# A change to a kernel

A Trainium2 kernel in raw Bass. Each change is traced through the code before it is run; then its result is given, and at the end why.

## The inputs

The reference program's inputs, by name, type and shape:

~~~text
x: float32 [32, 32, 256]
ctx_768: float32 [32, 257, 192]
L0_xattn_Wq: float32 [256, 1024]
L0_xattn_Wk: float32 [192, 1024]
L0_xattn_Wv: float32 [192, 1024]
L0_xattn_Wo: float32 [1024, 256]
L0_xattn_bo: float32 [256]
L0_attn_W_qkv: float32 [256, 768]
L0_attn_b_qkv: float32 [768]
L0_attn_W_out: float32 [256, 256]
L0_attn_b_out: float32 [256]
L0_attn_rel_bias: float32 [513, 16]
L0_ffn_w_gate: float32 [704, 256]
L0_ffn_w_up: float32 [704, 256]
L0_ffn_w_down: float32 [256, 704]
L1_xattn_Wq: float32 [256, 256]
L1_xattn_bq: float32 [256]
L1_xattn_Wk: float32 [192, 256]
L1_xattn_bk: float32 [256]
L1_xattn_Wv: float32 [192, 256]
L1_xattn_bv: float32 [256]
L1_xattn_Wo: float32 [256, 256]
L1_xattn_bo: float32 [256]
L1_attn_Wq: float32 [256, 256]
L1_attn_Wk: float32 [256, 256]
L1_attn_Wv: float32 [256, 256]
L1_attn_gamma: float32 [1]
L1_ffn_W: float32 [256, 256]
L1_ffn_b: float32 [256]
L1_ffn_V_r: float32 [256, 32]
L1_ffn_C: float32 [256, 32]
L2_xattn_w_q: float32 [256, 1024]
L2_xattn_w_k: float32 [192, 1024]
L2_xattn_w_v: float32 [192, 1024]
L2_xattn_w_o: float32 [1024, 256]
L2_xattn_b_o: float32 [256]
L2_attn_key_w: float32 [256, 256]
L2_attn_key_b: float32 [256]
L2_attn_vq_w: float32 [512, 256]
L2_attn_out_w: float32 [256, 256]
L2_attn_out_b: float32 [256]
L2_ffn_gate_w: float32 [256, 8]
L2_ffn_gate_b: float32 [8]
L2_ffn_w1: float32 [8, 256, 1024]
L2_ffn_b1: float32 [8, 1024]
L2_ffn_w2: float32 [8, 1024, 256]
L2_ffn_b2: float32 [8, 256]
L3_xattn_ln1_g: float32 [256]
L3_xattn_ln1_b: float32 [256]
L3_xattn_ln2_g: float32 [192]
L3_xattn_ln2_b: float32 [192]
L3_xattn_Wq: float32 [256, 256]
L3_xattn_bq: float32 [256]
L3_xattn_Wk: float32 [192, 256]
L3_xattn_bk: float32 [256]
L3_xattn_Wv: float32 [192, 256]
L3_xattn_bv: float32 [256]
L3_xattn_Wo: float32 [256, 256]
L3_xattn_bo: float32 [256]
L3_attn_Wq: float32 [256, 256]
L3_attn_bq: float32 [256]
L3_attn_Wk: float32 [256, 256]
L3_attn_bk: float32 [256]
L3_attn_Wv: float32 [256, 256]
L3_attn_bv: float32 [256]
L3_attn_Wo: float32 [256, 256]
L3_attn_bo: float32 [256]
L3_ffn_Wg: float32 [256, 8]
L3_ffn_bg: float32 [8]
L3_ffn_W1: float32 [8, 256, 1024]
L3_ffn_b1: float32 [8, 1024]
L3_ffn_W2: float32 [8, 1024, 256]
L3_ffn_b2: float32 [8, 256]
~~~

## The kernel

This version passes the check below. Parts that the changes do not touch are left out, as marked.

~~~python
from contextlib import ExitStack
import numpy as np
import concourse.bass as bass
from concourse import mybir
ALU = mybir.AluOpType
ACT = mybir.ActivationFunctionType
F32 = mybir.dt.float32
F32R = mybir.dt.float32r
U32 = mybir.dt.uint32
BF16 = mybir.dt.bfloat16
AX = mybir.AxisListType
P = 128
BATCH, SEQ, D = 32, 32, 256
TOKENS = BATCH * SEQ
TILES = TOKENS // P
PER_TILE = P // SEQ
CD = D // P
HALF = 512
EPS = 1e-5
STAGES = list(range(12))
class Core:
    def __init__(self, nc, ctx, dram):
# ... lines 23 to 26 left out
        self.ident = ctx.enter_context(nc.sbuf_tensor("ident", [P, P], F32))
        self.ones = ctx.enter_context(nc.sbuf_tensor("ones", [1, HALF], F32))
        self.neghalf = ctx.enter_context(nc.sbuf_tensor("neghalf", [P, TILES], F32))
        self.bank = [ctx.enter_context(nc.psum_tensor(f"bank{i}", [P, 512], F32)) for i in range(8)]
class Stage:
    def __init__(self, core, ctx, name):
        self.core, self.ctx, self.name, self.sems = core, ctx, name, []
# ... lines 34 to 37 left out
    def sb(self, name, shape, dt=F32):
        return self.ctx.enter_context(self.core.nc.sbuf_tensor(f"{self.name}_{name}", shape, dt))
    def sem(self, name):
        self.sems.append(self.core.nc.alloc_semaphore(f"{self.name}_{name}"))
        return self.sems[-1]
class Chain:
    def __init__(self, eng, sem, start=0):
        self.eng, self.sem, self.n, self.start = eng, sem, 0, start
# ... lines 46 to 49 left out
class Norm:
    def __init__(self, st, twice=False):
        self.core, self.twice = st.core, twice
# ... lines 53 to 60 left out
        self.xn_ready = st.sem("ln_xn_ready")
        self.turned = st.sem("ln_turned")
        self.xnT_ready = st.sem("ln_xnT_ready")
    def dve(self, dve, meanwhile=None):
        nc, xn = self.core.nc, self.core.xn
        for n in range(2 if self.twice else 1):
            x = xn if n else self.core.x
            for t in range(TILES):
                if n:
                    dve.wait_ge(self.xn_ready, t + 1)
                nc.vector.bn_stats(self.stats[:, t, :], x[:, t, :]).then_inc(self.stats_done, 1)
            if n:
                dve.wait_ge(self.xn_ready, TILES)
# ... lines 74 to 79 left out
            for t in range(TILES):
                nc.vector.tensor_scalar(xn[:, t, :], x[:, t, :], self.mv[:, t, 0:1], self.rstd[:, t:t + 1],
                                        ALU.subtract, ALU.mult).then_inc(self.xn_ready, 1)
    def pool(self, pool, meanwhile=None):
        nc = self.core.nc
        for n in range(2 if self.twice else 1):
            pool.wait_ge(self.mv_ready, (n + 1) * TILES)
            if n:
                pool.wait_ge(self.xn_ready, TILES)
# ... lines 89 to 94 left out
    def pe(self, pe):
        core = self.core
        for t in range(TILES):
            pe.wait_ge(self.xn_ready, (TILES if self.twice else 0) + t + 1)
            for c in range(CD):
                last = core.nc.tensor.transpose(core.bank[2 * (t // 4) + c][:, (t % 4) * P:(t % 4 + 1) * P],
                                                core.xn[:, t, c * P:(c + 1) * P], core.ident[:, :])
            if t % 4 == 3:
                last.then_inc(self.turned, 1)
    def act(self, act):
        core = self.core
        for g in range(TILES // 4):
            act.wait_ge(self.turned, g + 1)
            for c in range(CD):
                core.nc.scalar.copy(core.xnT[:, c, g * HALF:(g + 1) * HALF],
                                    core.bank[2 * g + c][:, :]).then_inc(self.xnT_ready, 1)
def stage_low_rank(core):
    nc, d = core.nc, core.dram
    with ExitStack() as ctx:
        st = Stage(core, ctx, "lowrank")
        ln = Norm(st)
# ... lines 116 to 137 left out
        def _(pe):
# ... lines 139 to 146 left out
            for t in range(TILES):
# ... lines 148 to 152 left out
                tok = slice(t * P, (t + 1) * P)
# ... lines 154 to 156 left out
                nc.tensor.matmul(y, core.ones[:, 0:P], b[:, :], start=False, stop=True).then_inc(y_done, 1)
        @block.scalar
        def _(act):
            ln.act(act)
            for n in range(2):
                act.wait_ge(xv_done, n + 1)
                nc.scalar.copy(xvT[:, n * HALF:(n + 1) * HALF], core.bank[4 + n][0:R, :]).then_inc(xv_ready, 1)
# ... lines 164 to 170 left out
def stage_cross_attention(core, name, wq, wk, wv, wo, bo, biases, head_dim, clamp):
    nc, d = core.nc, core.dram
    HEADS, GROUP = 16, 4
    KV, CTX = d["ctx_768"].shape[1:]
    C1, C2 = P, CTX - P
    AUG = CTX + 1
    KE = KV + 1
    stacked = biases is None
    K2 = P if stacked else AUG - C1
    L2 = C2 if stacked else K2
    INNER = HEADS * head_dim
    QCH = INNER // P
    HPC = HEADS // QCH
    QM = QCH // 2
    SCALE = head_dim ** -0.5
    whole = head_dim % 32 == 0
    GROUPS = HEADS // GROUP
    CTX_LOADS = 3 if stacked else 2
    UNITS = PER_TILE * GROUPS
    RING = 4
    M_FILLS, OUT_FILLS = 1 + GROUPS, 3
    EXP, TURN, PV, SCALE_O, TURN_O = 1, 2, 3, 4, 5
    V_WHEN = [0, 1, 2, 3]
    V_STEP, WO_STEP = 5, 13
    with ExitStack() as ctx:
        st = Stage(core, ctx, name)
# ... lines 197 to 208 stand in the diff
        ctxT1 = st.sb("ctxT1", [P, 2, KV])
        ctxT2 = st.sb("ctxT2", [K2, 2, KV])
        ctxN = st.sb("ctxN", [P, PER_TILE, 2, AUG])
        ctxT1_p = [st.sb(f"ctxT1_{n}", [P, PER_TILE, KE], F32R) for n in ("hi", "lo")]
# ... lines 213 to 215 left out
        qT = st.sb("qT", [P, QCH, P])
        qk1 = [st.sb(f"qk1_{n}", [P, 2, PER_TILE, HEADS, SEQ], F32R) for n in ("hi", "lo")]
        if stacked:
            qk2_both = st.sb("qk2", [P, 2, PER_TILE, HEADS, SEQ], F32R)
            qk2 = [qk2_both[0:C2], qk2_both[C2:P]]
        else:
            qk2 = [st.sb(f"qk2_{n}", [K2, 2, PER_TILE, HEADS, SEQ], F32R)[:] for n in ("hi", "lo")]
        negmax = st.sb("negmax", [P, RING])
        clamped = st.sb("clamped", [P, 2, KV]) if clamp else None
        probs = st.sb("probs", [P, RING, KV])
# ... lines 226 to 237 stand in the diff
        qk_hi_ready = st.sem("qk_hi_ready")
        ctx_loaded = [st.sem(f"ctx_loaded{b}") for b in range(PER_TILE)]
        rows_loaded = [st.sem(f"rows_loaded{b}") for b in range(PER_TILE)]
        m0_filled, m0_free = st.sem("m0_filled"), st.sem("m0_free")
        m1_filled, m1_free = st.sem("m1_filled"), st.sem("m1_free")
        m2_filled, m2_free = st.sem("m2_filled"), st.sem("m2_free")
# ... lines 244 to 252 left out
        o_scaled = st.sem("o_scaled")
        o_turned = st.sem("o_turned")
        oT_ready = st.sem("oT_ready")
        banks = [b[:, :] for b in core.bank]
        SB, TB, OB, OT, M0, M1, M2 = banks[0:2], *banks[2:8]
# ... lines 258 to 265 left out
        def known(j, n):
            return isinstance(j, int) and j == n
        def wk_of(h, part):
            f = slice(part * P, (part + 1) * P)
            if whole:
                r = slice((h % HPC) * head_dim, (h % HPC + 1) * head_dim)
                return wk_s[r, h // HPC, f], qT[r, h // HPC, :]
            return wk_s[:, h, f], qT[:, h // HPC, :]
        def heads_of(g):
            return range(g // 2 * 8, g // 2 * 8 + 8)
        def qk_of(z, g, odd):
            hi_lo = [qk1[0][:], qk1[1][:]] if g % 2 == 0 else [qk2_both[:], qk2[1]] if stacked else qk2
            return [x[:, z, :, g // 2 * 8 + odd:g // 2 * 8 + 8:2, :] for x in hi_lo]
        def turned_heads(bank, g, lo=False):
            rows = slice(0, P) if g % 2 == 0 else slice(C2 if stacked and lo else 0, K2)
            return bank[rows, :].rearrange("p (j b q) -> p b j q", j=GROUP, q=SEQ)
        def steps_of(s, j):
            def at(lag):
                u = s - lag
                if u >= 0:
                    return None if known(j, TILES) else (j, u)
                return None if known(j, 0) else (j - 1, u + UNITS)
            return at
        @block.sync
        def _(sp):
            def load(i, b):
                n = bass.ds(i * PER_TILE + b, 1)
                T = d["ctxT"][n].rearrange("a c k -> c (a k)")
                sp.dma_start(ctxT1[:, b % 2, :], T[0:C1, :]).then_inc(ctx_loaded[b], 16)
                if stacked:
                    for r in range(2):
                        sp.dma_start(ctxT2[r * C2:(r + 1) * C2, b % 2, :], T[C1:CTX, :]).then_inc(ctx_loaded[b], 16)
                else:
                    sp.dma_start(ctxT2[:, b % 2, :], T[C1:AUG, :]).then_inc(ctx_loaded[b], 16)
            def load_rows(i, b):
                rows = d["ctxA"][bass.ds(i * PER_TILE + b, 1)]
                sp.dma_start(ctxN[:, b, :, :], rows[:, 0:2 * P, :].rearrange("a (c p) f -> p (a c) f", p=P)).then_inc(rows_loaded[b], 16)
                sp.dma_start(ctx_last[:, b, :], rows[:, 2 * P, :].rearrange("a f -> (a f)").partition_broadcast(P)).then_inc(rows_loaded[b], 16)
            sp.dma_start(wq_s[:, :, :], wq.rearrange("(c p) n -> p c n", p=P)).then_inc(wq_loaded, 16)
            if biases:
                sp.dma_start(bq_s[:, :], biases[0].rearrange("(a n) -> a n", a=1)).then_inc(wq_loaded, 16)
            sp.dma_start(wk_s[:, :, :], wk.rearrange("(c p) f -> p c f", p=P)).then_inc(wk_loaded, 16)
            for b in range(PER_TILE):
                if b >= 2:
                    sp.wait_ge(ctx_split, (b - 1) * 2)
# ... lines 311 to 321 stand in the diff
                    load(i, b)
                    sp.wait_ge(o_summed, (i - 1) * UNITS + GROUPS * (b + 1) + RING)
                    load_rows(i, b)
        @block.gpsimd
        def _(pool):
# ... lines 327 to 335 left out
                for n, (src, hi, lo) in enumerate(chunks):
                    pool.wait_ge(ctx_hi_ready, (i * PER_TILE + b) * 2 + n + 1)
                    nc.gpsimd.tensor_tensor(lo, src[0:lo.shape[0]], hi[0:lo.shape[0]], ALU.subtract).then_inc(ctx_split, 1)
# ... lines 339 to 344 stand in the diff
                    split(i, b)
        @block.tensor
        def _(pe):
            ln.pe(pe)
            pe.wait_ge(wq_loaded, 32 if biases else 16)
            pe.wait_ge(ln.xnT_ready, 2 * CD)
            def queries(j, m, chunks):
                bank, filled, free = [(M0, m0_filled, m0_free), (M1, m1_filled, m1_free)][m]
                for k in chunks:
# ... lines 354 to 356 left out
                    for c in range(CD):
                        mm = nc.tensor.matmul(bank[:, k * P:(k + 1) * P], wq_s[:, c, ch * P:(ch + 1) * P],
                                              core.xnT[:, c, bass.ds(j * P, P)], start=(c == 0), stop=(c == CD - 1 and not biases))
                    if biases:
                        mm = nc.tensor.matmul(bank[:, k * P:(k + 1) * P], bq_s[:, ch * P:(ch + 1) * P],
                                              core.ones[:, 0:P], start=False, stop=True)
                    if k == QM - 1:
                        mm.then_inc(filled, 1)
            def to_context(j, n):
                g, odd = divmod(n, 2)
# ... lines 367 to 370 left out
                pe.wait_ge(free, j * M_FILLS + 2 + g)
                for k in range(GROUP):
                    w, q = wk_of(heads_of(g)[2 * k + odd], g % 2)
                    mm = nc.tensor.matmul(bank[:, k * P:(k + 1) * P], w, q, start=True, stop=True)
                mm.then_inc(filled, 1)
            def scores(j, z, u):
                b, g = divmod(u, GROUPS)
                if u == 0:
                    pe.wait_ge(m0_free, (j + 1) * M_FILLS + 1)
                    pe.wait_ge(m1_free, (j + 1) * M_FILLS + 1)
                if g == 0:
                    pe.wait_ge(ctx_split, (j * PER_TILE + b + 1) * 2)
                pe.wait_ge(probs_ready, j * UNITS + u + 1)
                out = SB[u % 2][:, 0:KE]
                unit = lambda qk: qk[:, z, b, g * GROUP:(g + 1) * GROUP, :]
# ... lines 386 to 393 left out
            def turn_probs(j, u):
                pe.wait_ge(probs_ready, j * UNITS + u + 1 + 2)
                pe.wait_ge(probsT_ready, j * UNITS + u + 1)
                for c in range(2):
                    mm = nc.tensor.transpose(TB[:, c * P:(c + 1) * P], probs[:, u % RING, c * P:(c + 1) * P], core.ident[:, :])
                mm.then_inc(turned, 1)
            def probs_ctx(j, u):
                pe.wait_ge(probsT_ready, j * UNITS + u + 1 + 1)
                pe.wait_ge(o_summed, j * UNITS + u + RING)
                if u % GROUPS == 0:
                    pe.wait_ge(rows_loaded[u // GROUPS], (j + 1) * 32)
                for c in range(2):
                    mm = nc.tensor.matmul(OB[:, 0:AUG], probsT[:, u % RING, c * P:(c + 1) * P], ctxN[:, u // GROUPS, c, :],
                                          start=(c == 0), stop=(c == 1))
# ... lines 408 to 443 stand in the diff
                to_context(0, n)
            def tile(j, z):
                for s in range(UNITS):
                    at = steps_of(s, j)
                    ahead = not known(j, TILES - 1) and not known(j, TILES)
                    behind = not known(j, 0)
# ... lines 450 to 454 left out
                    if ahead and 4 <= s < 4 + 2 * GROUPS:
                        to_context(j + 1, s - 4)
                    if at(TURN):
                        turn_probs(*at(TURN))
                    if at(PV):
                        probs_ctx(*at(PV))
                    if behind and s - V_STEP in V_WHEN:
                        n = V_WHEN.index(s - V_STEP)
                        values(j - 1, n // 2, range(4 * n, 4 * n + 4))
                    if behind and WO_STEP <= s < WO_STEP + 2:
                        project(j - 1, s - WO_STEP, 2)
                    if at(TURN_O):
                        turn_out(*at(TURN_O))
            every_tile(pe, tile)
        @block.scalar
        def _(act):
# ... lines 471 to 474 left out
            act.sem_inc(o_scaled, RING)
            act.sem_inc(o_turned, RING)
            act.sem_inc(oT_ready, 2)
            def queries(j):
                act.wait_ge(m0_filled, j * M_FILLS + 1)
                nc.scalar.mul(qT[:, 0:QM, :], M0[:, 0:QM * P].rearrange("p (j n) -> p j n", n=P), SCALE).then_inc(m0_free, 1)
            def to_context(j, z, g, odd):
                bank, filled = [(M0, m0_filled), (M1, m1_filled)][odd]
                act.wait_ge(filled, j * M_FILLS + 2 + g)
                nc.scalar.copy(qk_of(z, g, odd)[0], turned_heads(bank, g)).then_inc(qk_hi_ready, 1)
            def exp(j, u):
                act.wait_ge(negmax_ready, j * UNITS + u + 1)
                act.wait_ge(o_summed, j * UNITS + u + 1)
                src = clamped[:, u % 2, :] if clamp else SB[u % 2][:, 0:KV]
# ... lines 489 to 505 stand in the diff
                    nc.scalar.activation(to, of, ACT.Identity, bias=bv_s[:, m:m + 1]).then_inc(m2_free, 1)
                else:
                    nc.scalar.copy(to, of).then_inc(m2_free, 1)
            queries(0)
            for n in range(2 * GROUPS):
                to_context(0, 0, n // 2, n % 2)
            def tile(j, z):
                for s in range(UNITS):
                    at = steps_of(s, j)
                    ahead = not known(j, TILES - 1) and not known(j, TILES)
                    behind = not known(j, 0)
                    if at(EXP):
                        exp(*at(EXP))
                    if at(SCALE_O):
                        scale_out(*at(SCALE_O))
                    if ahead and s == 1:
                        queries(j + 1)
                    if behind and s - V_STEP - 1 in (V_WHEN[1], V_WHEN[3]):
                        values(j - 1, V_WHEN.index(s - V_STEP - 1) // 2)
                    if ahead and 4 <= s < 4 + 2 * GROUPS:
                        to_context(j + 1, 1 - z, (s - 4) // 2, s % 2)
                    if at(TURN_O):
                        turned_out(*at(TURN_O))
            every_tile(act, tile)
        @block.vector
        def _(dve):
# ... lines 532 to 535 left out
            def queries(j):
                dve.wait_ge(m1_filled, j * M_FILLS + 1)
                nc.vector.tensor_scalar(qT[:, QM:QCH, :], M1[:, 0:QM * P].rearrange("p (j n) -> p j n", n=P), SCALE, None,
                                        ALU.mult).then_inc(m1_free, 1)
            def to_context(j, z, g, odd):
# ... lines 541 to 544 left out
                dve.wait_ge(qk_hi_ready, j * 2 * GROUPS + 2 * g + odd + 1)
# ... lines 546 to 548 left out
            def largest(j, u):
                dve.wait_ge(scores_done, j * UNITS + u + 1)
                src = SB[u % 2][:, 0:KV]
                if clamp:
                    nc.vector.tensor_scalar(clamped[:, u % 2, :], src, -clamp, clamp, ALU.max, ALU.min).then_inc(clamp_done, 1)
                    dve.wait_ge(clamp_done, j * UNITS + u + 1)
                    src = clamped[:, u % 2, :]
                nc.vector.tensor_reduce(negmax[:, u % RING:u % RING + 1], src, AX.X, ALU.max, negate=True).then_inc(negmax_ready, 1)
            def turned_probs(j, u):
                dve.wait_ge(turned, j * UNITS + u + 1)
                nc.vector.tensor_copy(probsT[:, u % RING, :], TB[:, 0:2 * P]).then_inc(probsT_ready, 1)
            def sum_out(j, u):
                dve.wait_ge(pv_done, j * UNITS + u + 1)
                dve.wait_ge(o_scaled, j * UNITS + u + 1)
                nc.vector.scalar_tensor_tensor(o_sum[:, u % RING, :], ctx_last[:, u // GROUPS, :], probs[:, u % RING, KV - 1:KV],
                                               OB[:, 0:AUG], ALU.mult, ALU.add).then_inc(o_summed, 1)
                dve.wait_ge(o_summed, j * UNITS + u + 1 + RING)
                nc.vector.reciprocal(rsum[:, u % RING:u % RING + 1], o_sum[:, u % RING, CTX:CTX + 1]).then_inc(rsum_ready, 1)
            def add(j):
                dve.wait_ge(m2_filled, (j + 1) * OUT_FILLS)
                xi = core.x[:, bass.ds(j, 1), :].rearrange("p a n -> p (a n)")
                nc.vector.tensor_tensor(xi, xi, M2[:, 0:D], ALU.add).then_inc(m2_free, 1)
            queries(0)
            for n in range(2 * GROUPS):
                to_context(0, 0, n // 2, n % 2)
            def tile(j, z):
                for s in range(UNITS):
                    at = steps_of(s, j)
                    ahead = not known(j, TILES - 1) and not known(j, TILES)
                    behind = not known(j, 0)
                    if ahead and 5 <= s < 5 + 2 * GROUPS:
# ... lines 580 to 583 left out
                        turned_probs(*at(TURN))
                    if at(PV):
                        sum_out(*at(PV))
                    if ahead and s == 3:
# ... lines 588 to 593 stand in the diff
    stage_cross_attention(core, "xattn0", d["L0_xattn_Wq"], d["L0_xattn_Wk_T"], d["L0_xattn_Wv"], d["L0_xattn_Wo"],
                          d["L0_xattn_bo"], None, 64, None)
def stage_xattn1(core):
    d = core.dram
# ... lines 598 to 603 left out
def stage_attn0(core):
    nc, d = core.nc, core.dram
    HEADS, HD = 16, 16
    HPC = P // HD
    SCALE = HD ** -0.5
    with ExitStack() as ctx:
        st = Stage(core, ctx, "attn0")
        ln = Norm(st)
# ... lines 612 to 615 left out
        bo = st.sb("bo", [1, D])
        rel = st.sb("rel", [P, HEADS, SEQ])
# ... lines 618 to 621 left out
        k_heads = st.sb("k_heads", [P, 2, CD, PER_TILE, HPC, SEQ])
        s_rel = st.sb("s_rel", [P, 2, HEADS, SEQ])
        s_max = st.sb("s_max", [P, 2, HEADS])
        s_sub = st.sb("s_sub", [P, 2, HEADS, SEQ])
        probs = st.sb("probs", [P, 2, HEADS, SEQ])
        probsT = st.sb("probsT", [P, 2, HEADS, P])
        rsum = st.sb("rsum", [P, 2, HEADS])
        psum = st.sb("psum", [P, 2, HEADS])
# ... lines 630 to 642 left out
        o_turned = st.sem("o_turned")
        oT_ready = st.sem("oT_ready")
# ... lines 645 to 647 left out
        bank = [b[:, :] for b in core.bank]
        LOADS = 7
        block = ctx.enter_context(nc.Block())
        def spread_keys(eng, t, c):
            k = kT[:, c, t * P:(t + 1) * P].rearrange("p (b k) -> p b k", b=PER_TILE).unsqueeze(2)
            m = head_of[:, :].unsqueeze(1).unsqueeze(3)
            full = [P, PER_TILE, HPC, SEQ]
            return eng.tensor_tensor(k_heads[:, t % 2, c], k.broadcast_to(full), m.broadcast_to(full), ALU.mult)
        @block.sync
        def _(sp):
# ... lines 658 to 661 left out
            sp.dma_start(bo[:, :], d["L0_attn_b_out"].rearrange("(a n) -> a n", a=1)).then_inc(loaded, 16)
# ... lines 663 to 675 left out
        def _(pe):
            ln.pe(pe)
            pe.wait_ge(loaded, 16 * LOADS)
            for n in range(2):
                pe.wait_ge(ln.xnT_ready, CD * (n + 1))
                for f in range(4):
# ... lines 682 to 693 left out
                    nc.tensor.matmul(out, core.ones[:, 0:P], bv[:, :], start=False, stop=True).then_inc(v_done, 1)
            pe.wait_ge(qk_ready, 8)
            pe.wait_ge(v_ready, 8)
            for s in range(TILES + 3):
                if s < TILES:
# ... lines 699 to 703 left out
                    for c in range(CD):
                        for b in range(PER_TILE):
                            q = qT[:, c, t * P + b * SEQ:t * P + (b + 1) * SEQ]
                            mm = nc.tensor.matmul(bank[t % 2][b * SEQ:(b + 1) * SEQ, c * D:(c + 1) * D], q, k_heads[:, t % 2, c, b],
# ... lines 708 to 718 left out
                if 2 <= s <= TILES + 1:
                    t = s - 2
                    pe.wait_ge(o_ready, t + 1)
                    if t >= 2:
                        pe.wait_ge(oT_ready, t - 1)
                    for c in range(CD):
                        mm = nc.tensor.transpose(bank[4 + t % 2][:, c * P:(c + 1) * P], o[:, t % 2, c * P:(c + 1) * P], core.ident[:, :])
                    mm.then_inc(o_turned, 1)
                if s >= 3:
                    t = s - 3
                    pe.wait_ge(oT_ready, t + 1)
# ... lines 730 to 734 left out
                    nc.tensor.matmul(y, core.ones[:, 0:P], bo[:, :], start=False, stop=True).then_inc(y_done, 1)
        @block.scalar
        def _(act):
            ln.act(act)
            for t in range(TILES):
                act.wait_ge(v_done, t + 1)
                nc.scalar.copy(v[:, t, :], bank[6 + t % 2][:, 0:D]).then_inc(v_ready, 1)
            for s in range(TILES + 2):
# ... lines 743 to 748 left out
                if s >= 2:
                    t = s - 2
                    act.wait_ge(o_turned, t + 1)
                    if t >= 2:
                        act.wait_ge(y_done, t - 1)
                    nc.scalar.copy(oT[:, t % 2], bank[4 + t % 2][:, 0:D].rearrange("p (c n) -> p c n", c=CD)).then_inc(oT_ready, 1)
        @block.vector
        def _(dve):
# ... lines 757 to 767 left out
            for s in range(TILES + 4):
# ... lines 769 to 773 left out
                if 1 <= s <= TILES:
# ... lines 775 to 788 left out
                    for b in range(PER_TILE):
                        r = slice(b * SEQ, (b + 1) * SEQ)
                        last = nc.vector.transpose(probsT[r, z, :, r], probs[r, z])
                    last.then_inc(probsT_ready, 1)
                if 2 <= s <= TILES + 1:
# ... lines 794 to 796 left out
                    if t >= 2:
                        dve.wait_ge(o_turned, t - 1)
                    nc.vector.tensor_tensor(o[:, z].rearrange("p (h e) -> p h e", h=HEADS),
                                            bank[2 + z][:, 0:D].rearrange("p (h e) -> p h e", h=HEADS),
                                            rsum[:, z].unsqueeze(2).broadcast_to([P, HEADS, HD]), ALU.mult).then_inc(o_ready, 1)
# ... lines 802 to 805 left out
def stage_one_head(core, name, wq, wk, wv, wo, b_qk, bv, bo, gamma):
    nc, d = core.nc, core.dram
    soft_theta = gamma is None
    with ExitStack() as ctx:
        st = Stage(core, ctx, name)
        ln = Norm(st)
# ... lines 812 to 819 left out
        rsum = st.sb("rsum", [P, TILES])
# ... lines 821 to 832 left out
        if soft_theta:
            wo_s, bo_s, bv_s, b_s = st.sb("wo", [P, CD, D]), st.sb("bo", [1, D]), st.sb("bv", [1, D]), st.sb("b", [P, 2 * CD])
# ... lines 835 to 837 left out
            tanh_ready, o_ready, o_turned = st.sem("tanh_ready"), st.sem("o_ready"), st.sem("o_turned")
            oT_ready, y_done = st.sem("oT_ready"), st.sem("y_done")
# ... lines 840 to 844 left out
        bank = [b[:, :] for b in core.bank]
# ... lines 846 to 848 left out
        def _(sp):
            for n, m in enumerate([wq, wk, wv]):
                sp.dma_start(w[:, :, n * D:(n + 1) * D], m.rearrange("(c p) n -> p c n", p=P)).then_inc(loaded, 16)
            if soft_theta:
                sp.dma_start(wo_s[:, :, :], wo.rearrange("(c p) n -> p c n", p=P)).then_inc(loaded, 16)
                sp.dma_start(bo_s[:, :], bo.rearrange("(a n) -> a n", a=1)).then_inc(loaded, 16)
# ... lines 855 to 857 left out
            else:
                sp.dma_start(gamma_s[:, :], gamma.partition_broadcast(P)).then_inc(loaded, 16)
        @block.gpsimd
        def _(pool):
            ln.pool(pool)
            nc.gpsimd.memset(probsT[:, :, :], 0.0).then_inc(probsT_zero, 1)
            if not soft_theta:
                pool.wait_ge(ln.xn_ready, TILES)
                nc.gpsimd.tensor_tensor(x_plus[:, :, :], core.x[:, :, :], core.xn[:, :, :], ALU.add).then_inc(x_plus_ready, 1)
        @block.tensor
        def _(pe):
# ... lines 869 to 899 left out
            for s in range(TILES + (2 if soft_theta else 0)):
# ... lines 901 to 905 left out
                if soft_theta and 1 <= s <= TILES:
                    t = s - 1
                    pe.wait_ge(o_ready, t + 1)
                    if t >= 2:
                        pe.wait_ge(oT_ready, t - 1)
                    for c in range(CD):
                        mm = nc.tensor.transpose(bank[4 + t % 2][:, c * P:(c + 1) * P], o[:, t % 2, c * P:(c + 1) * P], core.ident[:, :])
                    mm.then_inc(o_turned, 1)
                if soft_theta and s >= 2:
                    t = s - 2
                    pe.wait_ge(oT_ready, t + 1)
# ... lines 917 to 921 left out
                    nc.tensor.matmul(y, core.ones[:, 0:P], bo_s[:, :], start=False, stop=True).then_inc(y_done, 1)
        @block.scalar
        def _(act):
            ln.act(act)
            for t in range(TILES):
                act.wait_ge(v_done, t + 1)
                nc.scalar.copy(v[:, t, :], bank[6 + t % 2][:, 0:D]).then_inc(v_ready, 1)
# ... lines 929 to 934 left out
            if soft_theta:
                for t in range(TILES):
                    act.wait_ge(o_turned, t + 1)
                    if t >= 2:
                        act.wait_ge(y_done, t - 1)
                    nc.scalar.copy(oT[:, t % 2], bank[4 + t % 2][:, 0:D].rearrange("p (c n) -> p c n", c=CD)).then_inc(oT_ready, 1)
        @block.vector
        def _(dve):
# ... lines 943 to 968 left out
            for b in range(PER_TILE):
                r = slice(b * SEQ, (b + 1) * SEQ)
                last = nc.vector.transpose(probsT[r, :, r], probs[r, :, :])
            last.then_inc(probsT_ready, 1)
# ... lines 973 to 982 left out
            for s in range(TILES + 2):
                if s < TILES:
                    t = s
                    dve.wait_ge(pv_done, t + 1)
                    if t >= 2:
                        dve.wait_ge(o_turned, t - 1)
                    nc.vector.tensor_scalar(o[:, t % 2], bank[2 + t % 2][:, 0:D], rsum[:, t:t + 1], None, ALU.mult).then_inc(o_ready, 1)
# ... lines 990 to 1000 left out
class Fp4:
# ... lines 1002 to 1010 left out
        self.mag, self.low = st.sb("fp4_mag", [P, n]), st.sb("fp4_low", [P, n])
# ... lines 1012 to 1016 left out
    def act(self, act, item, n):
        mag, low = self.mag[:, 0:n], self.low[:, 0:n]
        act.wait_ge(self.c_ready, 1)
        act.wait_ge(self.mag_ready, item + 1)
        self.nc.scalar.activation(low, mag, ACT.Relu, bias=1.0, scale=-1.0).then_inc(self.below, 1)
        act.wait_ge(self.below, item + 1)
        self.nc.scalar.activation(low, low, ACT.Identity, bias=self.c[:, 0:1]).then_inc(self.low_ready, 1)
    def __call__(self, dve, step, src, size, sign, sign_ready, item, k, out, n):
# ... lines 1025 to 1027 left out
        mag, low, high, lost, q = (a[:, 0:n] for a in (self.mag, self.low, self.high, self.lost, self.q))
# ... lines 1029 to 1044 left out
def stage_fp4_ffn(core):
# ... lines 1046 to 1051 left out
    HN = FF // 2
    XN = TILES // 2 * D
    with ExitStack() as ctx:
        st = Stage(core, ctx, "fp4")
        ln = Norm(st)
# ... lines 1057 to 1079 left out
        bank = [b[:, :] for b in core.bank]
# ... lines 1081 to 1148 left out
        def _(act):
# ... lines 1150 to 1152 left out
            act.wait_ge(ln.xn_ready, TILES)
# ... lines 1154 to 1159 left out
            for n, (sources, to, rows) in enumerate(jobs):
# ... lines 1161 to 1163 left out
                nc.scalar.copy(to, bank[6 + n % 2][0:rows, 0:len(sources) * P]).then_inc(turned_ready, 1)
            for s in range(TILES + 1):
# ... lines 1166 to 1172 left out
                if s >= 1:
# ... lines 1174 to 1177 left out
                    nc.scalar.copy(hT[:, t % 2, 0:4, :], bank[5].rearrange("p (k n) -> p k n", k=4)).then_inc(hT_ready, 1)
# ... lines 1179 to 1188 left out
        def _(dve):
# ... lines 1190 to 1192 left out
            dve.wait_ge(ln.xn_ready, TILES)
# ... lines 1194 to 1203 left out
            for s in range(TILES + 2):
                if s < TILES:
# ... lines 1206 to 1209 left out
                    for k in range(2):
                        mul = nc.vector.tensor_tensor(h[:, k * HN:(k + 1) * HN], gated[:, k * HN:(k + 1) * HN], bank[2 + k][:, 0:HN], ALU.mult)
                        if k == 1:
                            mul.then_inc(h_ready, 1)
# ... lines 1214 to 1223 left out
def stage_scan(core):
    nc, d = core.nc, core.dram
    HD = 16
    HALVES = CD * 2
    RING = 4
    LAG = 3
    with ExitStack() as ctx:
        st = Stage(core, ctx, "scan")
        ln = Norm(st)
# ... lines 1233 to 1235 left out
        bo = st.sb("bo", [1, D])
# ... lines 1237 to 1259 left out
        bank = [b[:, :] for b in core.bank]
# ... lines 1261 to 1263 left out
        def _(sp):
# ... lines 1265 to 1267 left out
            sp.dma_start(bo[:, :], d["L2_attn_out_b"].rearrange("(a n) -> a n", a=1)).then_inc(loaded, 16)
# ... lines 1269 to 1282 left out
        def _(pe):
# ... lines 1284 to 1318 left out
            for t in range(TILES):
# ... lines 1320 to 1324 left out
                nc.tensor.matmul(y, core.ones[:, 0:P], bo[:, :], start=False, stop=True).then_inc(y_done, 1)
        @block.scalar
        def _(act):
# ... lines 1328 to 1331 left out
            nc.scalar.copy(spread_r[:, :, :], spread[:, :, :]).then_inc(spread_ready, 1)
            for n in range(2):
# ... lines 1334 to 1337 left out
                for f in range(4):
                    act.wait_ge(vq_done, 4 * n + f + 1)
                    at = (f % 2) * TOKENS + n * HALF
                    nc.scalar.copy([vT_hi, qT][f // 2][:, at:at + HALF], bank[6 + f % 2]).then_inc(vq_ready, 1)
            act.wait_ge(vq_ready, 8)
            with act.Fori(0, HALVES) as i:
                act.wait_ge(product_ready, i * HD + RING)
                nc.scalar.copy(q_now[:, :], qT[:, bass.ds(i * HALF, HALF)]).then_inc(q_now_ready, 1)
                act.wait_ge(gathered, (i + 1) * HD + RING)
                nc.scalar.copy(hT[:, :, :].rearrange("p c n -> p (c n)")[:, bass.ds(i * HALF, HALF)], bank[2]).then_inc(hT_ready, 1)
        @block.vector
        def _(dve):
# ... lines 1350 to 1359 left out
            nc.vector.memset(decay[:, :].rearrange("p (b s) -> p b s", s=SEQ)[:, :, 0:1], 0.0).then_inc(decay_ready, 1)
# ... lines 1361 to 1373 left out
class Gate:
    def __init__(self, st, experts, wg, bg, logits):
        self.core, self.E, self.wg_dram, self.bg_dram, self.logits = st.core, experts, wg, bg, logits
# ... lines 1377 to 1382 left out
        self.top, self.index = st.sb("gate_top", [P, TILES, 8]), st.sb("gate_index", [P, TILES, 8], U32)
# ... lines 1384 to 1387 left out
    def sp(self, sp):
        sp.dma_start(self.wg[:, :, :], self.wg_dram.rearrange("(c p) e -> p c e", p=P)).then_inc(self.loaded, 16)
        sp.dma_start(self.bg[:, :], self.bg_dram.rearrange("(a e) -> a e", a=1)).then_inc(self.loaded, 16)
        sp.dma_start(self.number[:, :], self.core.dram["number"][0:self.E].partition_broadcast(P)).then_inc(self.loaded, 16)
    def pe(self, pe):
        core, nc = self.core, self.core.nc
# ... lines 1394 to 1430 left out
def stage_moe_capacity(core):
# ... lines 1432 to 1434 left out
    RING = 4
# ... lines 1436 to 1440 left out
    with ExitStack() as ctx:
        st = Stage(core, ctx, "moecap")
        ln = Norm(st)
        bank = [b[:, :] for b in core.bank]
# ... lines 1445 to 1451 left out
        number, row = st.sb("number", [P, TOP * TILES]), st.sb("row", [P, 1])
        zeros = st.sb("zeros", [P, D])
        before = st.sb("before", [P, TILES, E])
# ... lines 1455 to 1492 left out
        def _(sp):
            gate.sp(sp)
            sp.dma_start(up_to[:, :, :], d["up_to"]).then_inc(loaded, 16)
            sp.dma_start(number[:, :], d["number"][0:TOP * TILES].partition_broadcast(P)).then_inc(loaded, 16)
            sp.dma_start(row[:, :], d["number"][0:P].rearrange("(p a) -> p a", a=1)).then_inc(loaded, 16)
            sp.wait_ge(zeros_ready, 1)
            sp.dma_start(xin[0:SLOTS, :].rearrange("(n p) f -> p n f", p=P),
                         zeros[:, :].unsqueeze(1).broadcast_to([P, SLOTS // P, D])).then_inc(cleared, 16)
# ... lines 1501 to 1521 left out
        def _(pool):
# ... lines 1523 to 1526 left out
            pool.wait_ge(ln.xn_ready, TILES)
# ... lines 1528 to 1608 left out
        def _(act):
# ... lines 1610 to 1615 left out
            def turned_x(i, k):
# ... lines 1617 to 1619 left out
                nc.scalar.copy(xinT[:, z, :, :], XT[:, 0:CD * CAPACITY].rearrange("p (c n) -> p c n", c=CD)).then_inc(xT_ready, 1)
# ... lines 1621 to 1704 left out
def stage_moe(core):
# ... lines 1706 to 1712 left out
    with ExitStack() as ctx:
        st = Stage(core, ctx, "moe")
        ln = Norm(st)
        bank = [b[:, :] for b in core.bank]
# ... lines 1717 to 1727 left out
        before = st.sb("before", [P, TILES + 1, E])
# ... lines 1729 to 1773 left out
        def known(n, m):
            return isinstance(n, int) and n == m
# ... lines 1776 to 1778 left out
        def _(sp):
            gate.sp(sp)
            sp.dma_start(up_to[:, :, :], d["up_to"]).then_inc(loaded, 16)
            sp.dma_start(number[:, :], d["number"][0:BLOCKS].partition_broadcast(P)).then_inc(loaded, 16)
            sp.dma_start(not_behind[:, :, :], d["not_behind"].partition_broadcast(P)).then_inc(loaded, 16)
            sp.dma_start(b1[:, :, :], d["L3_ffn_b1_cols"].rearrange("e p f -> p e f")).then_inc(loaded, 16)
            sp.dma_start(b2[:, :, :], d["L3_ffn_b2"].partition_broadcast(P)).then_inc(loaded, 16)
            sp.wait_ge(zeros_ready, 1)
            sp.dma_start(xin.rearrange("(n p) f -> p n f", p=P),
                         zeros[:, :].unsqueeze(1).broadcast_to([P, BLOCKS, D])).then_inc(cleared, 16)
# ... lines 1789 to 1801 left out
        def _(pool):
# ... lines 1803 to 1806 left out
            pool.wait_ge(ln.xn_ready, TILES)
# ... lines 1808 to 1884 left out
        def _(act):
# ... lines 1886 to 1891 left out
            def turned_x(n, z):
                act.wait_ge(x_turned, n + 1)
                act.wait_ge(up_done, n * 2)
                nc.scalar.copy(xinT[:, z, :, :], XT[:, 0:D].rearrange("p (c n) -> p c n", c=CD)).then_inc(xT_ready, 1)
# ... lines 1896 to 1910 left out
        def _(dve):
# ... lines 1912 to 1953 left out
            def block_step(n, z, q):
                if not known(n, BLOCKS):
                    e = expert_of(dve, n)
                    dve.wait_ge(gelu_done, n * FCH)
                    nc.vector.tensor_copy(b1_now[:, z, :].unsqueeze(1), b1[:, bass.ds(e, 1), :]).then_inc(b1_ready, 1)
# ... lines 1959 to 1976 left out
def stage_xattn3(core):
    nc, d = core.nc, core.dram
    KV, CTX = d["ctx_768"].shape[1:]
    C1, C2, AUG = P, CTX - P, CTX + 1
# ... lines 1981 to 1986 left out
    with ExitStack() as ctx:
        st = Stage(core, ctx, "xattn3")
        ln = Norm(st, twice=True)
# ... lines 1990 to 1992 left out
        wv1, wv2 = st.sb("wv1", [P, D]), st.sb("wv2", [C2, D])
# ... lines 1994 to 1997 left out
        bo = st.sb("bo", [1, D])
# ... lines 1999 to 2009 left out
        negmax, rsum = st.sb("negmax", [P, 1]), st.sb("rsum", [P, 1])
        probs = st.sb("probs", [P, KV])
        probsT = st.sb("probsT", [KP, KCH, P])
        o_norm = st.sb("o_norm", [P, CTX])
        oT1, oT2 = st.sb("oT1", [P, P]), st.sb("oT2", [C2, P])
        aT = st.sb("aT", [P, CD, P])
# ... lines 2016 to 2028 left out
        o_turned, oT_ready = st.sem("o_turned"), st.sem("oT_ready")
        a_done, aT_ready = st.sem("a_done"), st.sem("aT_ready")
        y_done, x_done = st.sem("y_done"), st.sem("x_done")
        bank = [b[:, :] for b in core.bank]
# ... lines 2033 to 2080 left out
        def _(pool):
            nc.gpsimd.memset(neghalf[:, :, :], -0.5).then_inc(neghalf_ready, 1)
            nc.gpsimd.memset(norm[:, :, :, :, CTX:AUG], 1.0).then_inc(norm_one, 1)
# ... lines 2084 to 2091 left out
        def _(pe):
# ... lines 2093 to 2139 left out
            def tile(i, z, q):
# ... lines 2141 to 2144 left out
                pe.wait_ge(oT_ready, (i + 1) * 2)
# ... lines 2146 to 2162 left out
                nc.tensor.transpose(TURN[0:C2, P:2 * P], o_norm[:, C1:CTX], core.ident[:, :]).then_inc(o_turned, 1)
# ... lines 2164 to 2167 left out
                pe.wait_ge(oT_ready, (i + 2) * 2)
# ... lines 2169 to 2176 left out
                nc.tensor.matmul(WORK[:, 0:D], core.ones[:, 0:P], bo[:, :], start=False, stop=True).then_inc(y_done, 1)
            every_tile(pe, tile)
        @block.scalar
        def _(act):
# ... lines 2181 to 2189 left out
            def turned_context(i, z, b):
                act.wait_ge(n_turned, i * PER_TILE + b + 1)
                nc.scalar.copy(nT1[:, z, b, :], N1[:, 0:KCH * KP]).then_inc(nT_ready, 1)
# ... lines 2193 to 2215 left out
        def _(dve):
# ... lines 2217 to 2240 left out
            def normalise(i, z, b):
# ... lines 2242 to 2245 left out
                for c in range(KCH):
                    last = nc.vector.tensor_scalar(norm[:, z, b, c, 0:CTX], raw[:, z, b, c, :], mean[:, b, c:c + 1], rstd[:, b, c:c + 1],
# ... lines 2248 to 2304 left out
        core = Core(nc, ctx, dram)
# ... lines 2306 to 2325 left out
def kernel(**inputs):
# ... lines 2327 to 2339 left out
    ones = np.ones(ctx.shape[:2] + (1,), np.float32)
    data["ctxA"] = np.concatenate([ctx, ones], axis=2)
    data["ctxT"] = np.ascontiguousarray(np.swapaxes(data["ctxA"], 1, 2))
    HEADS, HD = 16, 16
# ... lines 2344 to 2384 left out
~~~

## The check

Each version is built for the chip and then run in the instruction-level simulator with its race detector on. The run must end, and the outputs must be finite and agree with the reference within bounds. A version can fail by a data race, a semaphore race, a deadlock, NaN or inf, wrong values, a read of memory that it has not written, or a refusal by the build. The simulator fills memory that was never written with NaN and refuses most reads of bytes that still belong to an earlier tile.

## Change 1, to the kernel above

~~~diff
--- before.py
+++ after.py
@@ -197,12 +197,12 @@
         ln = Norm(st)
         wq_s = st.sb("wq", [P, CD, INNER])
         wo_s = st.sb("wo", [P, QCH, D])
-        bo_s = st.sb("bo", [1, D])
+        bo_s = st.sb("bo", [P, D])
         wk_s = st.sb("wk", [P, QCH if whole else HEADS, 2 * P])
         if whole:
-            wv1, wv2 = st.sb("wv1", [P, INNER]), st.sb("wv2", [C2, INNER])
+            wv1, wv2 = st.sb("wv1", [P, INNER]), st.sb("wv2", [P, INNER])
         else:
-            wv1, wv2 = st.sb("wv1", [P, HEADS, P]), st.sb("wv2", [C2, HEADS, P])
+            wv1, wv2 = st.sb("wv1", [P, HEADS, P]), st.sb("wv2", [P, HEADS, P])
         if biases:
             bq_s = st.sb("bq", [1, INNER])
             bv_s = st.sb("bv", [P, QCH])
@@ -226,12 +226,14 @@
         probsT = st.sb("probsT", [P, RING, 2 * P])
         o_sum = st.sb("o_sum", [P, RING, AUG])
         rsum = st.sb("rsum", [P, RING])
-        o_norm = st.sb("o_norm", [P, RING, CTX])
+        o_norm1 = st.sb("o_norm1", [P, RING, C1])
+        o_norm2 = st.sb("o_norm2", [P, RING // 2, 2, C2])
         oT1 = st.sb("oT1", [P, HEADS, PER_TILE, SEQ])
-        oT2 = st.sb("oT2", [C2, HEADS, PER_TILE, SEQ])
+        oT2 = st.sb("oT2", [P, GROUPS // 2, GROUP, PER_TILE, SEQ])
         aT = st.sb("aT", [P, QCH, P])
         wq_loaded, wk_loaded = st.sem("wq_loaded"), st.sem("wk_loaded")
         wv_loaded, wo_loaded = st.sem("wv_loaded"), st.sem("wo_loaded")
+        bo_loaded, bo_added = st.sem("bo_loaded"), st.sem("bo_added")
         zeros_ready = st.sem("zeros_ready")
         ctx_hi_ready = st.sem("ctx_hi_ready")
         ctx_split = st.sem("ctx_split")
@@ -311,11 +313,12 @@
                 load(0, b)
                 load_rows(0, b)
             sp.dma_start(wv1[:], wv[0:C1]).then_inc(wv_loaded, 16)
-            sp.dma_start(wv2[:], wv[C1:CTX]).then_inc(wv_loaded, 16)
+            for k in range(2):
+                sp.dma_start(wv2[k * C2:(k + 1) * C2], wv[C1:CTX]).then_inc(wv_loaded, 16)
             if biases:
                 sp.dma_start(bv_s[:, :], biases[1]).then_inc(wv_loaded, 16)
             sp.dma_start(wo_s[:, :, :], wo.rearrange("(c p) n -> p c n", p=P)).then_inc(wo_loaded, 16)
-            sp.dma_start(bo_s[:, :], bo.rearrange("(a n) -> a n", a=1)).then_inc(wo_loaded, 16)
+            sp.dma_start(bo_s[:, :], bo.partition_broadcast(P)).then_inc(bo_loaded, 16)
             with sp.Fori(1, TILES) as i:
                 for b in range(PER_TILE):
                     sp.wait_ge(ctx_split, (i * PER_TILE + b - 1) * 2)
@@ -339,6 +342,10 @@
             pool.wait_ge(zeros_ready, 1)
             for b in range(PER_TILE):
                 split(0, b)
+            pool.wait_ge(bo_loaded, 16)
+            pool.wait_ge(ln.xn_ready, TILES)
+            nc.gpsimd.tensor_tensor(core.x[:, :, :], core.x[:, :, :], bo_s[:, :].unsqueeze(1).broadcast_to([P, TILES, D]),
+                                    ALU.add).then_inc(bo_added, 1)
             with pool.Fori(1, TILES) as i:
                 for b in range(PER_TILE):
                     pool.wait_ge(o_summed, (i - 1) * UNITS + GROUPS * (b + 1) + RING)
@@ -408,36 +415,40 @@
                 mm.then_inc(pv_done, 1)
             def turn_out(j, u):
                 pe.wait_ge(o_scaled, j * UNITS + u + 1 + RING)
-                pe.wait_ge(oT_ready, (j * UNITS + u + 1) * 2)
-                nc.tensor.transpose(OT[:, 0:P], o_norm[:, u % RING, 0:C1], core.ident[:, :])
-                nc.tensor.transpose(OT[0:C2, P:2 * P], o_norm[:, u % RING, C1:CTX], core.ident[:, :]).then_inc(o_turned, 1)
+                pe.wait_ge(oT_ready, j * UNITS // 2 * 3 + u // 2 * 3 + u % 2 + 2)
+                mm = nc.tensor.transpose(OT[:, 0:P], o_norm1[:, u % RING, :], core.ident[:, :])
+                if u % 2:
+                    mm = nc.tensor.transpose(OT[:, P:2 * P], o_norm2[:, u % RING // 2, :, :], core.ident[:, :])
+                mm.then_inc(o_turned, 1)
             def values(j, m, heads):
                 for h in heads:
                     k = h // HPC - m * QM
                     if h == m * HEADS // 2:
-                        pe.wait_ge(wv_loaded, 48 if biases else 32)
-                        pe.wait_ge(oT_ready, (j + 1) * UNITS * 2 + 2)
+                        pe.wait_ge(wv_loaded, 64 if biases else 48)
+                        pe.wait_ge(oT_ready, (j + 1) * UNITS // 2 * 3 + 2)
                         pe.wait_ge(m2_free, j * OUT_FILLS + m + 1)
+                    g = h // GROUP
+                    low = slice(g % 2 * C2, (g % 2 + 1) * C2)
                     if whole:
                         out = M2[(h % HPC) * head_dim:(h % HPC + 1) * head_dim, k * P:(k + 1) * P]
-                        v1, v2 = wv1[:, h * head_dim:(h + 1) * head_dim], wv2[:, h * head_dim:(h + 1) * head_dim]
+                        v1, v2 = wv1[:, h * head_dim:(h + 1) * head_dim], wv2[low, h * head_dim:(h + 1) * head_dim]
                         first = last = True
                     else:
-                        out, v1, v2 = M2[:, k * P:(k + 1) * P], wv1[:, h, :], wv2[:, h, :]
+                        out, v1, v2 = M2[:, k * P:(k + 1) * P], wv1[:, h, :], wv2[low, h, :]
                         first, last = h % HPC == 0, h % HPC == HPC - 1
                     nc.tensor.matmul(out, v1, oT1[:, h, :, :], start=first, stop=False)
-                    mm = nc.tensor.matmul(out, v2, oT2[:, h, :, :], start=False, stop=last)
+                    mm = nc.tensor.matmul(out, v2, oT2[low, g // 2, h % GROUP, :, :], start=False, stop=last)
                     if h == (m + 1) * HEADS // 2 - 1:
                         mm.then_inc(m2_filled, 1)
             def project(j, part, parts):
                 n = max(QCH // parts, 1)
                 for c in range(part * n, min((part + 1) * n, QCH)):
                     if c == 0:
-                        pe.wait_ge(wo_loaded, 32)
+                        pe.wait_ge(wo_loaded, 16)
                         pe.wait_ge(m2_free, j * OUT_FILLS + 3)
-                    nc.tensor.matmul(M2[:, 0:D], aT[:, c, :], wo_s[:, c, :], start=(c == 0), stop=False)
+                    mm = nc.tensor.matmul(M2[:, 0:D], aT[:, c, :], wo_s[:, c, :], start=(c == 0), stop=(c == QCH - 1))
                     if c == QCH - 1:
-                        nc.tensor.matmul(M2[:, 0:D], core.ones[:, 0:P], bo_s[:, :], start=False, stop=True).then_inc(m2_filled, 1)
+                        mm.then_inc(m2_filled, 1)
             for m in range(2):
                 queries(0, m, range(QM))
             for n in range(2 * GROUPS):
@@ -489,17 +500,20 @@
                 nc.scalar.activation(probs[:, u % RING, :], src, ACT.Exp, bias=negmax[:, u % RING:u % RING + 1]).then_inc(probs_ready, 1)
             def scale_out(j, u):
                 act.wait_ge(rsum_ready, j * UNITS + u + 1)
-                act.wait_ge(o_turned, j * UNITS + u + 1)
-                nc.scalar.mul(o_norm[:, u % RING, :], o_sum[:, u % RING, 0:CTX], rsum[:, u % RING:u % RING + 1]).then_inc(o_scaled, 1)
+                act.wait_ge(o_turned, j * UNITS + u + 2 - u % 2)
+                factor = rsum[:, u % RING:u % RING + 1]
+                nc.scalar.mul(o_norm1[:, u % RING, :], o_sum[:, u % RING, 0:C1], factor)
+                nc.scalar.mul(o_norm2[:, u % RING // 2, u % 2, :], o_sum[:, u % RING, C1:CTX], factor).then_inc(o_scaled, 1)
             def turned_out(j, u):
                 b, g = divmod(u, GROUPS)
                 heads = slice(g * GROUP, (g + 1) * GROUP)
                 act.wait_ge(o_turned, j * UNITS + u + 1 + RING)
                 nc.scalar.copy(oT1[:, heads, b, :], OT[:, 0:P].rearrange("p (h q) -> p h q", q=SEQ)).then_inc(oT_ready, 1)
-                nc.scalar.copy(oT2[:, heads, b, :], OT[0:C2, P:2 * P].rearrange("p (h q) -> p h q", q=SEQ)).then_inc(oT_ready, 1)
+                if u % 2:
+                    nc.scalar.copy(oT2[:, g // 2, :, b, :], OT[:, P:2 * P].rearrange("p (h q) -> p h q", q=SEQ)).then_inc(oT_ready, 1)
             def values(j, m):
                 if biases:
-                    act.wait_ge(wv_loaded, 48)
+                    act.wait_ge(wv_loaded, 64)
                 act.wait_ge(m2_filled, j * OUT_FILLS + m + 1)
                 to, of = aT[:, m * QM:(m + 1) * QM, :], M2[:, 0:QM * P].rearrange("p (j n) -> p j n", n=P)
                 if biases:
@@ -588,6 +602,8 @@
                         queries(j + 1)
                     if behind and s == WO_STEP + 2:
                         add(j - 1)
+                    if known(j, 0) and s == UNITS - 1:
+                        dve.wait_ge(bo_added, 1)
             every_tile(dve, tile)
 def stage_xattn0(core):
     d = core.dram
~~~

### Trace

1. Hunks in order.
- `bo_s` becomes [P, D]; `wv2` grows from C2 to P partitions.
- `o_norm` splits into `o_norm1`, `o_norm2` [P, 2, 2, C2]; `oT2` becomes [P, 2, 4, 4, 32]; new `bo_loaded`, `bo_added`.
- SP: `wv2` loaded twice (one more 16 on `wv_loaded`); `bo_s` broadcast on `bo_loaded`; `wo_loaded` now reaches 16.
- Pool: adds `bo_s` into `core.x`.
- PE: `turn_out` transposes the pair on odd u into OT; new `oT_ready` counts; `values` reads `wv2[low]`, `oT2[low]` into M2; `project` loses the bias matmul.
- ACT: `scale_out` in two muls, new `o_turned` count; `turned_out` copies `oT2` on odd u; `wv_loaded` 64.
- DVE: wait on `bo_added`.

2. Shapes. `qk2_both[0:C2], qk2_both[C2:P]` and the two `ctxT2[r * C2:(r + 1) * C2]` loads with K2 = P give C2 = 64, CTX = 192. UNITS = 16, QCH = 8 for head_dim 64, HPC = 2, QM = 4. `wv2[k*64:(k+1)*64]` fills all 128 partitions. `o_norm2[:, slot, :, :]` is 128 contiguous columns, so the transpose fills `OT[:, 128:256]`: partitions 0-63 from the even unit, 64-127 from the odd. SBUF: partition growth costs no bytes per partition, `o_norm` totals 4·192 floats as before, and `oT2` falls from 8 KiB to 4 KiB.

3. Values. Pair (u-1, u) has the same b and groups g-1, g. The copy lands at `oT2[:, g // 2, :, b, :]`; rows `low` for even g are 0-63 and for odd g 64-127, matching `slice(g % 2 * C2, ...)`, with head `h % GROUP` in the column split. Both `wv2` halves hold `wv[C1:CTX]`. The indexing agrees. Both operands start on the same partition, 0 or 64, which is a legal tile position.

4. `oT_ready` count. Preset 2; per tile 16 + 8 = 24. `j * UNITS // 2 * 3` = 24j (left to right; whether `//` works on a register j depends on `every_tile`, whose lines are left out). `turn_out(j,u)` must wait for the copies of unit u-1. u=0: 2, met by the preset. u=1: 3, after unit 0's one copy. u=2: 5, after 1+2 copies. u=15: 21+1+2 = 24; units 0-14 give 15+7 = 22, plus 2 is 24. j=1, u=0: 26 = 2+24. `values` waits `(j+1)*24+2`, the whole tile. Exact everywhere.

5. Overwrite of `oT2` against `values(j-1)` reads, issued at s = 5..8. Unit 0 is turned at s=5, unit 1 at s=6. Is `oT2` overwritten before it is read? `turned_out(j,1)` writes `oT2[:, 0, :, 0, :]` (groups 0, 1) after `turn_out(j,1)`, which follows `values` n=0 (s=5) and n=1 (s=6, placed before `turn_out` in the step). Unit 3 at s=8 follows n=2, n=3. The Trainium skill, TensorE: Matmul & The Clock Gate, states that matmuls start and end in program order, so `o_turned` covers these reads.

6. `o_norm` reuse. `o_turned` preset 4; the value 4+u+1 means unit u turned. Even u writes half 0 of the slot last read by `turn_out(u-3)`, needing u+2; the wait is `u + 2 - 0`. Odd u writes half 1, read by `turn_out(u-4)`, needing u+1; the wait is u+1. Deadlock? `scale_out(u)` at s=u+4 needs `turn_out(u-3)` issued at s=u+2, which needs `o_scaled` of u-3 and, through `oT_ready`, the copies of unit u-4, which ACT issues at s=u+1. No cycle. `turn_out(u)` waits `o_scaled` u+1+4, covering both halves. The first mul carries no increment and relies on the second; ScalarE's queue is strict FIFO per the skill, which gives the order of execution; how the detector credits the earlier instruction is not stated.

7. Loads. `wv_loaded`: 3×16 = 48, plus `bv_s` 64; waits match. `wo_loaded` has one DMA, 16. `bo_loaded` has one DMA, 16.

8. Pool add on `core.x`. Readers before it: `bn_stats` and `tensor_scalar` of the norm; `pool.wait_ge(ln.xn_ready, TILES)` covers all 8 `tensor_scalar`, and these depend on the statistics. Operands are SBUF only, legal for GpSimd; a broadcast source is a read. Next accessor: `add(0)` at j=1, s=15; `dve.wait_ge(bo_added, 1)` at j=0, s=15 precedes it, provided j=0 is a Python int, as the `behind` test already requires. Cycle? `bo_loaded` needs SP past `ctx_split` ≥ 4, given by `split(0, 0..1)` ahead of the add. Pool's neighbours `split` touch other tensors. x + bo + projection equals the old sum.

9. `project`. The group now closes on c = 7 with `stop=True` and `m2_filled`; three fills per tile remain. The removed matmul carried no wait except the bo half of `wo_loaded`.

10. Row tiles on M2. With odd g the second matmul of each head uses operands on partitions 64-127, row position 64. The Trainium skill, PSUM — Partial Sum Buffer, warns that two TensorE writes from different row tiles of one tiling mode into one bank × quadrant collide. Is a K=64 row-0 write ever beside a K=64 row-64 write? Sequence for m=0: h3 gives K=128, then K=64 at row 0; h4 gives K=128, then K=64 at row 64. With head_dim 64, h3 writes partitions 64-127, columns 128-255; h4 writes partitions 0-63, columns 256-383. The two adjacent half tiles are in different quadrants and a full-row matmul lies between them. The same quadrants come from h2 (row 0) and h4 (row 64), with three matmuls between, two of them full-row, and no semaphore. In the non-whole case, `out` spans all partitions: h3 (row 0) and h4's second matmul (row 64) are separated by one K=128 matmul, which occupies every row group and so conflicts with both for weights. The odd-g matmul accumulates directly behind a K=128 matmul in the same bytes; those share rows 64-127 and differ in tiling mode, so they are not the disjoint row tiles of the warning. How a detector treats separated row tiles, the Trainium skill does not say. This stays open as a possibility, not a certainty.

11. Written bits. With head_dim 64 each head still opens with `start=first` on the K=128 matmul and accumulates once; in-order completion keeps each pair whole before the next `start` clears the bank.

12. OT bank. ACT's reads finish before the next PE write (step 4); PE's two writes precede the single `o_turned`. Even units never read `OT[:, P:2P]`, so no stale read arises; `oT2` is fully written by units 1, 3, ..., 15 before `values(0)`.

13. Weighing. Counts, slots, indices and the new `core.x` write all close. No fault is certain. The possible ones, in order: a PSUM conflict between row-0 and row-64 tiles in M2 (step 10), a builder refusal of `//` on a register j, and the unsignalled first mul. The riskiest new access is `nc.tensor.matmul(out, v2, oT2[low, ...])`, kept apart from the other half tile by the full-row `matmul(out, v1, oT1[:, h, :, :], ...)` issued before it. The forecast is a pass, with a data race as the next candidate.

Verdict before the run: it passes the check (chance of passing: 62 in 100).

### Result

The version failed with a data race.

~~~text
PsumBankConflict: PSUM bank conflict (core 0): PE WRITE(bank7) and the earlier PE WRITE(bank7) both use PSUM bank 7, partitions 0-31, and nothing orders them: the earlier instruction is PE instruction #354 and engine PE is only synchronized with PE instructions through #348. PSUM collision: two Tensor Engine matmuls from different row tiles (stationary operands at SBUF partitions 0 and 64, tiling mode 64x64) write the same PSUM bank quadrant (partitions 0-63 and 0-63) without ordering. The PE array runs different row tiles of one tiling mode concurrently; on trn2 this is NRT error 1004 (PSUM_COLLISION) at 4 or more fp32 columns per matmul and silently wrong sums at 1-2 columns.
Prior Instruction I-987 :  PE Matmult out=[dt.float32@bank7_set+128:[[512, 64], [1, 128]]] in=[dt.float32@xattn0_oT2_set+256:[[1024, 64], [1, 128]], dt.float32@xattn0_wv2_set+128:[[1024, 64], [1, 64]]] start_tensor_calc=False stop_tensor_calc=True tile_size=(64, 64) tile_position=(0, 0) 
Current Instruction I-1017 :  PE Matmult out=[dt.float32@bank7_set+256:[[512, 64], [1, 128]]] in=[dt.float32@xattn0_oT2_set+65536:[[1024, 64], [1, 128]], dt.float32@xattn0_wv2_set+65792:[[1024, 64], [1, 64]]] start_tensor_calc=False stop_tensor_calc=True tile_size=(64, 64) tile_position=(64, 0) 
~~~

## Trying a fix

Step 10 of the trace names this hazard. Bank7 is M2; I-987 (PE #354) is head 2's `wv2` matmul at row 0, I-1017 head 4's at row 64. PE is synchronized only through #348. The repair makes head 4 wait for head 3's completion, without changing operands.

~~~diff
--- before.py
+++ after.py
@@ -235,4 +235,5 @@
         wv_loaded, wo_loaded = st.sem("wv_loaded"), st.sem("wo_loaded")
         bo_loaded, bo_added = st.sem("bo_loaded"), st.sem("bo_added")
+        low_rows_done = st.sem("low_rows_done")
         zeros_ready = st.sem("zeros_ready")
         ctx_hi_ready = st.sem("ctx_hi_ready")
@@ -430,4 +431,6 @@
                     g = h // GROUP
                     low = slice(g % 2 * C2, (g % 2 + 1) * C2)
+                    if h % (2 * GROUP) == GROUP:
+                        pe.wait_ge(low_rows_done, j * 2 + m + 1)
                     if whole:
                         out = M2[(h % HPC) * head_dim:(h % HPC + 1) * head_dim, k * P:(k + 1) * P]
@@ -439,4 +442,6 @@
                     nc.tensor.matmul(out, v1, oT1[:, h, :, :], start=first, stop=False)
                     mm = nc.tensor.matmul(out, v2, oT2[low, g // 2, h % GROUP, :, :], start=False, stop=last)
+                    if h % (2 * GROUP) == GROUP - 1:
+                        mm.then_inc(low_rows_done, 1)
                     if h == (m + 1) * HEADS // 2 - 1:
                         mm.then_inc(m2_filled, 1)
~~~

Heads 3 and 11 each add one, so the waits before heads 4 and 12 are 2j + 1 and 2j + 2, always preceded by their increments on PE. Returning from row 64 to row 0 already passes an `m2_free` wait, which follows the reader of the filled bank. The risks are whether the detector credits PE's wait on its own semaphore, and a second fault such as the unsignalled first mul; both seem modest. Chance of passing: 84 in 100.

The patched version passed the check.

The pass confirms that PE's wait on its own `low_rows_done` orders heads 3 and 4, and 11 and 12, for the check; the patched version was not run on a chip. This cures the fault and keeps the whole change. The wait also holds head 4's and head 12's full-row `matmul(out, v1, ...)`, though a wait just before the `v2` matmul would do. No run tested either pair of heads alone.

## Why change 1 failed

The Trainium skill, PSUM — Partial Sum Buffer, gives the deciding rule: software must order writes from different row tiles of one tiling mode into one bank × quadrant. Before the change every `oT2` and `wv2` operand started at partition 0, so there was one row tile.

The skill records errors on the chip for such writes when they overlap. Whether this pair overlaps, with other matmuls between, is not settled (not run).

The trace in hindsight. Step 10 named the reported pair: "The same quadrants come from h2 (row 0) and h4 (row 64)", with "no semaphore". It then left the point as "a possibility, not a certainty". Step 13 closed it with "kept apart from the other half tile by the full-row `matmul(out, v1, oT1[:, h, :, :], ...)`".

This assumed that an intervening K=128 matmul orders two row tiles. The PSUM page that the step cites leaves that ordering to software. The printed `if h == m * HEADS // 2` shows no wait of `values` at head 4. The calls issued between do wait, but the message shows that their waits do not cover head 2.

"Three matmuls between" counts only the M2 writes. Head 2 is issued at s=5 and head 4 at s=6, so `turn_out`, `scores`, `to_context`, `turn_probs` and `probs_ctx` also lie between where their conditions hold.

The other two suspicions, `//` on j and the first mul without an increment, both remain in the patched version, so the check accepts them. The counts in steps 4 to 7 hold on recount.

To carry over. When a change moves the operands of a matmul that uses only part of the array's rows to another start partition, list every PE write of its tiling mode per PSUM bank × quadrant. At each switch of row tile within one bank × quadrant, find a semaphore wait that follows the completion of the earlier write or an explicit drain between the two writes, or put the two row tiles in different banks or quadrants; program order and full-row matmuls in between do not satisfy the check.
